# A change to a kernel

A Trainium2 kernel in raw Bass. Each change is traced through the code before it is run; then its result is given, and at the end why.

## The inputs

From the reference program:

~~~python
kernel_name = 'mk_conv_preact_d4_conv_nchw64_r2_4673d9'
~~~

The reference program's inputs, by name, type and shape:

~~~text
x: float32 [8, 32, 128, 128]
L0_conv_conv_w: float32 [32, 32, 3, 3]
L0_conv_conv_b: float32 [32]
L0_conv_bn_gamma: float32 [32]
L0_conv_bn_beta: float32 [32]
L0_conv_filt_x: float32 [1, 1, 3, 3]
L0_conv_filt_y: float32 [1, 1, 3, 3]
L1_conv_weight: float32 [32, 32, 3, 3]
L1_conv_bias: float32 [32]
L1_conv_op_w: float32 [81, 9]
L1_conv_op_b: float32 [81]
L2_conv_gate_w: float32 [1]
L2_conv_gate_b: float32 [1]
L3_conv_w1r: float32 [32, 32, 16, 16]
L3_conv_w1i: float32 [32, 32, 16, 16]
L3_conv_w2r: float32 [32, 32, 16, 16]
L3_conv_w2i: float32 [32, 32, 16, 16]
L3_conv_conv_w: float32 [32, 32, 3, 3]
L3_conv_conv_b: float32 [32]
~~~

## The kernel

This version passes the check below. Parts that the changes do not touch are left out, as marked.

~~~python
from contextlib import ExitStack
import concourse.bass as bass
from concourse import mybir
F32 = mybir.dt.float32
BF16 = mybir.dt.bfloat16
ALU = mybir.AluOpType
ACT = mybir.ActivationFunctionType
AX = mybir.AxisListType
B, C, H, W = 8, 32, 128, 128
P = 128
G = P // C
RB = H // G
PW = W + 2
PLANE = (H + 2) * PW
TAIL = 8
CR = 4
CHUNKS = RB // CR
SPAN = CR * PW
NPX = CR * W
TAPS = 9
STACKS = 3
COMBOS = 21
ITEMS = 2 * COMBOS
MODES = 16
KX = 2 * MODES
BIAS_ROWS = 3
PAIRS = [(0, 0), (1, 0), (2, 0), (0, 1), (1, 1), (0, 2)]
KROWS = BIAS_ROWS + TAPS * len(PAIRS)
GN_EPS = BN_EPS = 1e-5
MAG_EPS = 1e-6
TRING = 6
START = 1
NORM_SLOTS = ((14, 70), (143, 157))
EVAC_CREDIT = 1
TANH_CREDIT = 1
MIX_CREDIT = 2
SLOTS = CHUNKS * COMBOS
BATCH_ITEMS = 2 * SLOTS
# ... lines 39 to 44 stand in the diff
for _name, _n in (("mean", P), ("var", P), ("same_o", P), ("quarter", P), ("eye_o", C), ("dog", 5 * P),
                  ("sobel", 5 * P), ("dft_h", 2 * KX), ("dft_w", 4 * MODES), ("idft_w", W), ("idft_h", 2 * H), ("parts", 3)):
    CONST[_name] = (_at, _at + _n)
    _at += _n
NCONST = _at
def pool_item(i):
# ... lines 51 to 60 left out
class Ticks:
    def __init__(self, eng, sem, base=0):
        self.eng, self.sem, self.base, self.n = eng, sem, base, 0
    def inc(self, ins):
        ins.then_inc(self.sem, 1)
        self.n += 1
        return ins
    def wait(self):
        self.eng.wait_ge(self.sem, START + self.base + self.n)
def four_layers(nc, x, conv0_w, conv0_b, bn_gamma, bn_beta, filt_x, filt_y, conv1_w, mix1_w, conv1_b, op_rows,
                gate_w, gate_b, w1r, w1i, w2r, w2i, conv3_w, conv3_b, consts, out):
# ... lines 72 to 78 stand in the diff
    rows_dram = dram("rows_dram", (B, KROWS - BIAS_ROWS, H * PW), BF16)
    y_dram = dram("y_dram", (B, C, H, W)).ap()
    x1_dram = dram("x1_dram", (B, C, H, W)).ap()
    l1_dram = dram("l1_dram", (B, C, H, W)).ap()
    l3_dram = dram("l3_dram", (B, C, H, W)).ap()
    x3_dram = dram("x3_dram", (B, C, H, W)).ap()
    spec_dram = dram("spec_dram", (KX, C, B * 2 * MODES)).ap()
    def image_rows(t, b):
        flat = t.ap()[bass.ds(b, 1), 0:C * PLANE].rearrange("a (c h w) -> (a h) c w", c=C, w=PW)
        return flat
# ... lines 89 to 91 left out
    with ExitStack() as ctx:
        def sb(name, shape, dt=F32):
            return ctx.enter_context(nc.sbuf_tensor(name, shape, dt))
        def once(name):
            return ctx.enter_context(nc.semaphore(name))
        counted = []
        def sem(name):
            counted.append(once(name))
            return counted[-1]
        xh = sb("xh", [P, C, W])
        xn = sb("xn", [P, C, PW])
        tmp = sb("tmp", [P, C, W])
        ypb = sb("ypb", [P, C * YPW])
        stack = sb("stack", [P, 2, STACKS, G, SPAN])
        cstack = sb("cstack", [3 * C, G, CSPAN])
        norms = sb("norms", [P, 2, G, SPAN], BF16)
        ring = sb("ring", [P, TRING, 2 * NPX])
        lo = sb("lo", [P, 2, NPX])
        lo3 = sb("lo3", [P, NPX])
        sq = sb("sq", [P, NPX])
        k = sb("k", [P, NCONST])
        circ = sb("circ", [P, 8, P])
# ... lines 114 to 124 stand in the diff
        powers = sb("powers", [P, C])
        bagg = sb("bagg", [P, 2])
        bsm = sb("bsm", [P, 8])
        bexp = sb("bexp", [P, 2 * C])
        bn_a = sb("bn_a", [P, C])
# ... lines 130 to 132 left out
        fil = sb("fil", [P, 2 * TAPS])
        f3 = sb("f3", [P, 9])
        f5 = sb("f5", [P, 5, 5])
        gate = sb("gate", [P, 2])
        gate_h = sb("gate_h", [P, 2])
        r2 = sb("r2", [P, W])
        rn = sb("rn", [P, W])
        ra = sb("ra", [P, W])
        rp = sb("rp", [P, 3, PW], BF16)
        gray = sb("gray", [P, W + 4])
        dog = sb("dog", [P, W + 2])
        cs = sb("cs", [P, 3, 2, 4, MODES, B])
        ps = ctx.enter_context(nc.psum_tensor("ps", [P, 8, NPX], F32))
        SUM, SIDE = 4, 6
        yp = ypb[:, :].rearrange("p (c w) -> p c w", c=C)
# ... lines 148 to 155 stand in the diff
        wm = stackf[:, 0:4 * C * 64].rearrange("p (r t o m) -> p r t o m", r=2, t=2, o=C)
        ys = ringf[:, 0:2048].rearrange("p (a b m) -> p a b m", a=8, b=B)
        v2 = stackf[0:KX, 0:C * B * 2 * MODES].rearrange("p (o b m) -> p o b m", o=C, b=B)
        v2b = xn[0:KX, :, :].rearrange("p c w -> p (c w)")[:, 0:C * 2 * MODES].rearrange("p (o m) -> p o m", o=C)
        u = ringf[:, 2048:4096].rearrange("p (m n) -> p m n", m=C // 2)
        xh2 = ypb[:, 0:C * W].rearrange("p (c w) -> p c w", c=C)
        tmp2 = stackf[:, C * B * 2 * MODES:C * B * 2 * MODES + C * W].rearrange("p (c w) -> p c w", c=C)
        def const(name, rows=P):
            a, b = CONST[name]
            return k[0:rows, a:b]
        dogm = const("dog").rearrange("p (a n) -> p a n", a=5)
        sobm = const("sobel").rearrange("p (a n) -> p a n", a=5)
        dftw = const("dft_w").rearrange("p (r n) -> p r n", r=2)
        idftw = const("idft_w")
        class Norm:
            def __init__(self, name):
# ... lines 172 to 183 stand in the diff
            "xh_loaded", "y_loaded", "bn_applied", "relu_done", "c5_mm", "c3_mm", "c3_sq", "c5_used", "c3_used"))
        x1_stored, xn1_stored, norm_sq, norm_sum, norm_root, norm_split, parts_stored, rows_stored = (sem(n) for n in (
            "x1_stored", "xn1_stored", "norm_sq", "norm_sum", "norm_root", "norm_split", "parts_stored", "rows_stored"))
        norm_split_in = sem("norm_split_in")
        stack_loaded, norms_loaded = [sem("stack_loaded0"), sem("stack_loaded1")], [sem("norms_loaded0"), sem("norms_loaded1")]
        spread_mm, tanh_done, prod_dve, prod_pool, mix_mm, sum_evac = (sem(n) for n in (
            "spread_mm", "tanh_done", "prod_dve", "prod_pool", "mix_mm", "sum_evac"))
        l1_stored = [sem("l1_stored0"), sem("l1_stored1")]
        x1_loaded, l1_loaded, x2_done, gray_done, dog_mm, dog_copy, sob_mm, sob_sq, mag_sum, mag_root, att_tanh, gain_done = (sem(n) for n in (
            "x1_loaded", "l1_loaded", "x2_done", "gray_done", "dog_mm", "dog_copy", "sob_mm", "sob_sq", "mag_sum", "mag_root", "att_tanh", "gain_done"))
        att_mul, x3_done, x3_stored, xn3_stored, dfth_mm, dfth_copy, dftw_mm, dftw_copy = (sem(n) for n in (
            "att_mul", "x3_done", "x3_stored", "xn3_stored", "dfth_mm", "dfth_copy", "dftw_mm", "dftw_copy"))
        cstack_loaded, conv3_mm, conv3_evac, l3_stored = sem("cstack_loaded"), sem("conv3_mm"), sem("conv3_evac"), sem("l3_stored")
        wm_loaded, spec_mm, spec_copy, spec_stored, spec_loaded = (once(n) for n in ("wm_loaded", "spec_mm", "spec_copy", "spec_stored", "spec_loaded"))
        x3_loaded, l3_loaded = [sem("x3_loaded0"), sem("x3_loaded1")], [sem("l3_loaded0"), sem("l3_loaded1")]
        slice_done, idfth_mm, idfth_copy, idftw_mm, out_mul, out_done = (sem(n) for n in (
            "slice_done", "idfth_mm", "idfth_copy", "idftw_mm", "out_mul", "out_done"))
        out_stored = [sem("out_stored0"), sem("out_stored1")]
# ... lines 202 to 209 stand in the diff
        LOAD_STACK = 16 * 4 * STACKS
        LOAD_CONV = 16 * 3
        X2_SLOT, NORM2_SLOT, GRAY_SLOT, ATT_SLOT = 14, 18, 31, 42
        NORM3_SLOT, DFT_SLOT = 50, 62
        BN_SLOT, RELU_SLOT, FILT_SLOT, FILT_STEP = 64, 71, 75, 8
# ... lines 215 to 217 left out
        def _(sp):
            def rows_in(tile, image, loaded):
                rows = image.rearrange("a c h w -> (a h) c w")
                for h0 in (0, H // 2):
                    sp.dma_start(tile[h0:h0 + H // 2, :, :], rows[h0:h0 + H // 2]).then_inc(loaded, 16)
            def at(t, b):
                return t[bass.ds(b, 1)]
            def conv_window(dst, src, b, chunk, loaded):
                for dx in range(3):
                    sp.dma_start(dst[C * dx:C * dx + C, :, :], window(src, b, C, chunk * CR * PW + dx, CSPAN)).then_inc(loaded, 16)
            def layer1_chunk(b, chunk):
                par = chunk % 2
                for j in range(4 * STACKS):
                    s, q = divmod(j, 4)
                    dy, dx = divmod(min(j, 8), 3)
                    sp.dma_start(stack[C * q:C * q + C, par, s, :, :],
# ... lines 234 to 283 stand in the diff
                rows_in(xh, at(x, h), xh_loaded)
            def store_x1(h):
                sp.wait_ge(gn1.stats, START + h + 1)
                sp.dma_start(x1_dram[bass.ds(h, 1)].rearrange("a c h w -> (a h) c w"), xh[:, :, :]).then_inc(x1_stored, 16)
            def store_xn1(h):
                sp.wait_ge(gn1.out, START + h + 1)
                sp.dma_start(image_rows(pad1, h)[1:H + 1], xn[:, :, :]).then_inc(xn1_stored, 16)
            def store_norms(h):
                sp.wait_ge(norm_split, START + h + 1)
                own = parts_dram.ap()[bass.ds(h, 1), 0:3 * PLANE].rearrange("a (c h w) -> (a h) c w", c=3, w=PW)
                sp.dma_start(own[1:H + 1], rp[:, :, :]).then_inc(parts_stored, 16)
            def spread_norms(h):
                sp.wait_ge(parts_stored, START + 16 * (h + 1))
                settle(sp)
                shifted = bass.AP(tensor=parts_dram, offset=0, ap=[[3 * PLANE + TAIL, B], [1, 3], [1, 2 * PLANE + 2 * PW + H * PW]])
                for n, (_, part) in enumerate(PAIRS):
                    for dy in range(3):
                        r0 = TAPS * n + 3 * dy
                        first = part * PLANE + dy * PW
                        sp.dma_start(rows_dram.ap()[bass.ds(h, 1), r0:r0 + 3].rearrange("a k n -> (a k) n"),
                                     shifted[bass.ds(h, 1), :, first:first + H * PW].rearrange("a k n -> (a k) n")).then_inc(rows_stored, 16)
# ... lines 305 to 309 left out
            def tail_loads(t, heads):
                for par in range(2):
                    sp.wait_ge(l1_stored[par], START + 16 * HALF * (t + 1))
# ... lines 313 to 317 left out
            def store_x3(t):
                sp.wait_ge(x3_done, START + 4 * (t + 1))
                sp.dma_start(x3_dram[bass.ds(t, 1)].rearrange("a c h w -> (a h) c w"), xh[:, :, :]).then_inc(x3_stored, 16)
            def store_xn3(t):
                sp.wait_ge(gn3.out, START + t + 1)
                sp.dma_start(image_rows(pad3, t)[1:H + 1], xn[:, :, :]).then_inc(xn3_stored, 16)
                sp.dma_start(image_rows(pad3, t)[0:1], xn[H - 1:H, :, :]).then_inc(xn3_stored, 16)
                sp.dma_start(image_rows(pad3, t)[H + 1:H + 2], xn[0:1, :, :]).then_inc(xn3_stored, 16)
            def conv3_chunk(t, chunk):
                if chunk == 0:
                    sp.wait_ge(xn3_stored, START + 48 * (t + 1))
                sp.wait_ge(conv3_mm, START + t * CHUNKS + chunk)
# ... lines 330 to 400 left out
            sp.dma_start(stackf[0:KX, 0:C * B * 2 * MODES], spec_dram.rearrange("x o m -> x (o m)")).then_inc(spec_loaded, 16)
            sp.wait_ge(l3_stored, START + 16 * B * CHUNKS)
            sp.wait_ge(x3_stored, START + 16 * B)
            with sp.Fori(0, B // 2) as i:
                for par, (xt, lt) in enumerate(((xh, tmp), (xh2, tmp2))):
                    sp.wait_ge(out_stored[par], START + 16 * i)
# ... lines 407 to 409 left out
                for par, (xt, lt) in enumerate(((xh, tmp), (xh2, tmp2))):
                    sp.wait_ge(out_done, START + 8 * (2 * i + par + 1))
                    settle(sp)
                    sp.dma_start(out[bass.ds(2 * i + par, 1)].rearrange("a c h w -> (a h) c w"), xt[:, :, :]).then_inc(out_stored[par], 16)
            for par in range(2):
                sp.wait_ge(out_stored[par], START + 16 * B // 2)
        @block.tensor
        def _(pe):
            def group_means(gn, n):
                pe.wait_ge(gn.stats, START + n + 1)
                for half, e in enumerate((1, 4)):
                    m = pe.matmul(ps[:, SIDE, 0:C], const("mean"), st[:, :, e], start=half == 0, stop=half == 1)
                m.then_inc(gn.mean, 1)
            def group_vars(gn, n):
                pe.wait_ge(gn.dev, START + n + 1)
# ... lines 425 to 434 stand in the diff
                    m.then_inc(done, 1)
# ... lines 436 to 454 stand in the diff
            pe.matmul(ps[:, 1, 0:2 * C], const("quarter"), bexp[:, :], start=True, stop=True).then_inc(bn_mat, 1)
            pe.wait_ge(filt_ready, 1)
            pe.wait_ge(op_ready, 1)
            pe.wait_ge(bn_ready, 1)
            def filter5(h, n, d0, d1):
# ... lines 460 to 466 left out
            def filter3(h, n, d0, d1, after):
# ... lines 468 to 471 left out
                for d in range(d0, d1):
                    m = pe.matmul(ps[:, SIDE + 1, :], circ[:, 5 + d, :], yp[:, 4 * n:4 * n + 4, 4 - d:4 - d + W], start=d == 0, stop=d == 2)
                if d1 == 3:
                    m.then_inc(c3_mm, 1)
            def conv3_chunk(t, chunk, dy, head):
                if dy == 0:
                    pe.wait_ge(cstack_loaded, START + LOAD_CONV * (t * CHUNKS + chunk + 1))
# ... lines 479 to 485 stand in the diff
                    m = pe.matmul(ps[:, SIDE + 1, 0:W], dogm[:, d, :], gray[:, d:d + W], start=d == 0, stop=d == 4)
                m.then_inc(dog_mm, 1)
            def sobel(t):
                pe.wait_ge(dog_copy, START + t + 1)
                for n, d in enumerate((0, 2)):
# ... lines 491 to 494 left out
            def dft_rows(t, n):
# ... lines 496 to 498 left out
                for c in range(QC * n, QC * n + QC):
                    at = 2 * KX * (c % QC)
                    m = pe.matmul(ps[:, SIDE, at:at + 2 * KX], xn[:, c, 1:W + 1], const("dft_h"), start=True, stop=True)
                m.then_inc(dfth_mm, 1)
            def dft_columns(t):
                pe.wait_ge(dfth_copy, START + 4 * (t + 1))
                for half in range(2):
                    for xx in range(4):
                        for q in range(4):
                            for r in range(2):
                                at = (4 * half + xx) * 2 * MODES
# ... lines 510 to 545 left out
            def layer1(b, tail, head):
                def spread(b, c, halves=(0, 1)):
                    chunk, s = divmod(c, COMBOS)
                    par = chunk % 2
# ... lines 550 to 559 left out
                def mix(c):
                    chunk, s = divmod(c, COMBOS)
                    par = chunk % 2
# ... lines 563 to 610 left out
            pe.wait_ge(sum_evac, START + EVAC_CREDIT + B * CHUNKS)
# ... lines 612 to 616 left out
            with pe.Fori(0, B) as b:
# ... lines 618 to 628 left out
                for half in range(2):
                    pe.wait_ge(idfth_copy, START + 2 * b + half + 1)
# ... lines 631 to 634 left out
                    for c in range(16 * half, 16 * half + 16):
                        rows, at = slice(2 * C * (c % 2), 2 * C * (c % 2) + 2 * C), W * (c % 16 // 4)
                        m = pe.matmul(ps[:, 4 + c % 4, at:at + W], u[rows, c // 2, :], idftw[rows, :], start=True, stop=True)
                    m.then_inc(idftw_mm, 1)
        @block.scalar
        def _(act):
            def rows_of(image, b, chunk):
# ... lines 642 to 656 stand in the diff
            def relu(h, q):
                act.wait_ge(bn_applied, START + 4 * h + q + 1)
                c0 = QC * q
                nc.scalar.activation(yp[:, c0:c0 + QC, 4:YPW], tmp[:, c0:c0 + QC, :], ACT.Relu)
                nc.scalar.activation(yp[:, c0:c0 + QC, 0:4], tmp[:, c0:c0 + QC, W - 4:W], ACT.Relu).then_inc(relu_done, 1)
            def gradient(h, n):
                act.wait_ge(c3_mm, START + 8 * h + n + 1)
                act.wait_ge(c3_used, START + 8 * h + n)
                nc.scalar.activation(sq[:, :], ps[:, SIDE + 1, :], ACT.Square).then_inc(c3_sq, 1)
            def squares(h, q):
                act.wait_ge(gn1.out, START + h + 1)
                nc.scalar.activation(tmp[:, QC * q:QC * q + QC, :], xn[:, QC * q:QC * q + QC, 1:W + 1], ACT.Square).then_inc(norm_sq, 1)
# ... lines 669 to 681 left out
            def conv3_out(t, chunk):
                act.wait_ge(conv3_mm, START + t * CHUNKS + chunk + 1)
                act.wait_ge(l3_stored, START + 16 * (t * CHUNKS + chunk))
                nc.scalar.activation(lo3[:, :], ps[:, SIDE + 1, :], ACT.Identity, bias=bias[:, 2:3]).then_inc(conv3_evac, 1)
                act.wait_ge(conv3_evac, START + t * CHUNKS + chunk + 1)
                act.dma_start(rows_of(l3_dram, t, chunk), lo3[:, :]).then_inc(l3_stored, 16)
            def tail_steps(t, c):
# ... lines 689 to 692 left out
                if c == GRAY_SLOT + 6:
                    act.wait_ge(dog_mm, START + t + 1)
                    nc.scalar.copy(dog[:, 1:W + 1], ps[:, SIDE + 1, 0:W]).then_inc(dog_copy, 1)
                if c == GRAY_SLOT + 8:
                    act.wait_ge(sob_mm, START + t + 1)
                    nc.scalar.activation(r2[:, :], ps[:, SIDE, 0:W], ACT.Square)
                    nc.scalar.activation(rn[:, :], ps[:, SIDE + 1, 0:W], ACT.Square).then_inc(sob_sq, 1)
# ... lines 700 to 717 left out
            def layer1(b, tail, head):
                def sum_out(b, chunk):
                    par = chunk % 2
# ... lines 721 to 752 left out
            for n in range(8):
                src = ps[:, n // 2, 256 * (n % 2):256 * (n % 2) + 256].rearrange("p (y r b) -> p b r y", y=MODES, r=2)
                nc.scalar.copy(ys[:, n, :, :].rearrange("p b (r y) -> p b r y", r=2), src).then_inc(spec_copy, 1)
            act.wait_ge(spec_loaded, 16)
            act.wait_ge(spec_copy, 8)
            with act.Fori(0, B) as b:
                act.wait_ge(idfth_mm, START + 2 * b)
                nc.scalar.copy(v2b, v2[:, :, bass.ds(b, 1), :].rearrange("p o b m -> p (o b) m")).then_inc(slice_done, 1)
                for half in range(2):
                    act.wait_ge(idfth_mm, START + 2 * b + half + 1)
# ... lines 763 to 766 left out
        def product(eng, b, n):
            chunk, s, half = n // ITEMS, n % ITEMS // 2, n % 2
            par = chunk % 2
            eng.wait_ge(tanh_done, START + TANH_CREDIT + b * BATCH_ITEMS + n + 1)
            eng.wait_ge(stack_loaded[par], START + LOAD_STACK * (b * HALF + chunk // 2 + 1))
# ... lines 772 to 775 left out
        def _(pool):
            for s in counted:
                pool.sem_inc(s, START)
            for s, credit in ((conv0_evac, EVAC_CREDIT), (conv0_stat, EVAC_CREDIT), (sum_evac, EVAC_CREDIT),
                              (tanh_done, TANH_CREDIT), (mix_mm, MIX_CREDIT)):
                pool.sem_inc(s, credit)
# ... lines 782 to 796 stand in the diff
                for n in range(BATCH_ITEMS):
                    if pool_item(n):
                        product(nc.gpsimd, b, n).then_inc(prod_pool, 1)
        @block.vector
        def _(dve):
            def quarter(tile, q):
                return tile[:, QC * q:QC * q + QC, :]
            def group_stats(gn, q):
                for c in range(QC * q, QC * q + QC):
                    m = nc.vector.bn_stats(st[:, c, :], xh[:, c, :])
                if q == 3:
                    m.then_inc(gn.stats, 1)
            def group_deviations(gn, n, t):
                dve.wait_ge(gn.mean, START + n + 1)
                t.inc(nc.vector.tensor_copy(mu[:, :], ps[:, SIDE, 0:C]))
                t.wait()
                for e, at in enumerate((1, 4)):
                    t.inc(nc.vector.tensor_tensor(dev2[:, :, e], st[:, :, at], mu[:, :], ALU.subtract))
                t.wait()
                t.inc(nc.vector.tensor_tensor(dev2[:, :, :], dev2[:, :, :], dev2[:, :, :], ALU.mult))
                t.wait()
                for e, at in enumerate((2, 5)):
                    m = nc.vector.scalar_tensor_tensor(out=dev[:, :, e], in0=dev2[:, :, e], scalar=float(W // 2), in1=st[:, :, at],
                                                       op0=ALU.mult, op1=ALU.add)
                m.then_inc(gn.dev, 1)
            GN_TICKS = 4
# ... lines 823 to 918 stand in the diff
            t.wait()
            dve.wait_ge(bn_dev, 1)
            t.inc(nc.vector.tensor_tensor(bsm[:, 3:4], bagg[:, 0:1], bsm[:, 2:3], ALU.subtract))
            t.wait()
            t.inc(nc.vector.tensor_tensor(bsm[:, 4:5], bsm[:, 3:4], bsm[:, 3:4], ALU.mult))
            t.wait()
            t.inc(nc.vector.tensor_tensor(bsm[:, 5:6], bsm[:, 4:5], bagg[:, 1:2], ALU.add))
            t.wait()
            nc.vector.tensor_scalar(bexp[:, 0:C], const("eye_o"), bsm[:, 2:3], None, ALU.mult)
            nc.vector.tensor_scalar(bexp[:, C:2 * C], const("eye_o"), bsm[:, 5:6], None, ALU.mult).then_inc(bn_dev, 1)
            dve.wait_ge(bn_mat, 2)
            t.inc(nc.vector.tensor_copy(bn_m[:, :], ps[:, 1, 0:2 * C]))
            nc.vector.tensor_scalar(sd[:, :], ps[:, 1, C:2 * C], BN_EPS, None, ALU.add).then_inc(bn_var, 1)
            dve.wait_ge(bn_sd, 1)
            t.inc(nc.vector.tensor_tensor(bn_a[:, :], rstd[:, :], gam[:, 0:C], ALU.mult))
            t.wait()
            t.inc(nc.vector.tensor_tensor(bn_b[:, :], bn_m[:, 0:C], bn_a[:, :], ALU.mult))
            t.wait()
            t.inc(nc.vector.tensor_tensor(bn_b[:, :], gam[:, C:2 * C], bn_b[:, :], ALU.subtract))
            t.wait()
# ... lines 939 to 942 left out
            def head_steps(h, c, t, first=False):
# ... lines 944 to 951 left out
                if 0 <= n < 8 and part == 5:
# ... lines 953 to 956 left out
                    nc.vector.tensor_tensor(xs, xs, ps[:, SIDE, :], ALU.add).then_inc(c5_used, 1)
                n, part = divmod(c - FILT_SLOT - FILT_STEP, FILT_STEP)
                if 0 <= n < 8 and part == 0:
# ... lines 960 to 962 left out
                    nc.vector.tensor_tensor(xs, xs, sq[:, :], ALU.add).then_inc(c3_used, 1)
# ... lines 964 to 1106 left out
def _constants():
    import numpy as np
    k = np.zeros((P, NCONST + 5 * P), np.float64)
    def put(name, a):
        lo, hi = CONST[name]
# ... lines 1112 to 1139 left out
def kernel(**inputs):
# ... lines 1141 to 1146 left out
    op_rows = np.zeros((KROWS, COMBOS, 4, C), np.float32)
# ... lines 1148 to 1163 left out
        "conv1_b": tile4(v["L1_conv_bias"]), "op_rows": op_rows.reshape(KROWS, COMBOS * P),
        "gate_w": v["L2_conv_gate_w"], "gate_b": v["L2_conv_gate_b"],
        "w1r": v["L3_conv_w1r"], "w1i": v["L3_conv_w1i"], "w2r": v["L3_conv_w2r"], "w2i": v["L3_conv_w2i"],
        "conv3_w": _by_column(v["L3_conv_conv_w"]), "conv3_b": tile4(v["L3_conv_conv_b"]), "consts": _constants(),
# ... lines 1168 to 1178 left out
~~~

## The check

Each version is built for the chip and then run in the instruction-level simulator with its race detector on. The run must end, and the outputs must be finite and agree with the reference within bounds. A version can fail by a data race, a semaphore race, a deadlock, NaN or inf, wrong values, a read of memory that it has not written, or a refusal by the build. The simulator fills memory that was never written with NaN and refuses most reads of bytes that still belong to an earlier tile.

## Change 1, to the kernel above

~~~diff
--- before.py
+++ after.py
@@ -39,6 +39,8 @@
 LEAD = 2
 QC = C // 4
 CSPAN = (CR + 2) * PW
+XROWS = RB + 2
+HALVES = 2
 YPW = W + 4
 CONST = {}
 _at = 0
@@ -72,7 +74,6 @@
     def dram(name, shape, dt=F32):
         return nc.dram_tensor(name, shape, dt, kind="Internal")
     PADDED = C * PLANE + TAIL
-    pad0 = dram("pad0", (B, PADDED))
     pad1 = dram("pad1", (B, PADDED))
     pad3 = dram("pad3", (B, PADDED))
     parts_dram = dram("parts_dram", (B, 3 * PLANE + TAIL), BF16)
@@ -114,11 +115,14 @@
         opw = sb("opw", [P, COMBOS, P], BF16)
         w_mix = sb("w_mix", [P, COMBOS, C])
         w_conv1 = sb("w_conv1", [P, STACKS, C])
-        w_conv = sb("w_conv", [3 * C, 2, 3, C])
+        w_conv = sb("w_conv", [3 * C, 3, C])
         bias = sb("bias", [P, 3])
         st = sb("st", [P, C, 6])
         dev = sb("dev", [P, C, 2])
         dev2 = sb("dev2", [P, C, 2])
+        agg0 = sb("agg0", [P, 2])
+        col0 = sb("col0", [P, 4])
+        w_conv0 = sb("w_conv0", [P, 3, 3, C])
         mu = sb("mu", [P, C])
         sd = sb("sd", [P, C])
         rstd = sb("rstd", [P, C])
@@ -148,8 +152,12 @@
         z = ypb[:, 0:C * 2 * KX].rearrange("p (c r x) -> p c r x", c=C, r=2)
         stackf = stack[:, :, :, :, :].rearrange("p a s g n -> p (a s g n)")
         ringf = ring[:, :, :].rearrange("p a n -> p (a n)")
-        stack0 = [stackf[0:3 * C, G * CSPAN * n:G * CSPAN * (n + 1)].rearrange("p (g n) -> p g n", g=G) for n in range(4)]
-        op_in = stackf[0:KROWS, 0:COMBOS * P]
+        xf = xn[:, :, :].rearrange("p c w -> p (c w)")
+        raw = [t[:, :, :].rearrange("p c w -> p (c w)") for t in (xh, tmp)]
+        halo = xf[:, COMBOS * P:COMBOS * P + 4 * W].rearrange("p (a e w) -> p a e w", a=2, e=2)
+        xpad = [stackf[:, XROWS * PW * n:XROWS * PW * (n + 1)].rearrange("p (r w) -> p r w", w=PW) for n in range(2)]
+        ylo = ypb[:, 0:2 * G * NPX].rearrange("p (a g n) -> p a g n", a=2, g=G)
+        op_in = xf[0:KROWS, 0:COMBOS * P]
         shift = ringf[:, 4096:4096 + 5 * P].rearrange("p (a n) -> p a n", a=5)
         bst = ringf[:, 5120:5120 + B * CHUNKS * 6].rearrange("p (n s) -> p n s", s=6)
         op_rest = ringf[0:KROWS, 0:COMBOS * P]
@@ -172,12 +180,12 @@
                 self.stats, self.mean, self.dev, self.var, self.shifted, self.root, self.out = (
                     sem(f"{name}_{s}") for s in ("stats", "mean", "dev", "var", "shifted", "root", "out"))
         gn0, gn1, gn2, gn3 = Norm("gn0"), Norm("gn1"), Norm("gn2"), Norm("gn3")
-        const_loaded, par_loaded, zero_ready, init_done, op_ready, filt_ready = (once(n) for n in (
-            "const_loaded", "par_loaded", "zero_ready", "init_done", "op_ready", "filt_ready"))
+        const_loaded, par_loaded, zero_ready, init_done, op_ready, filt_ready, w0_loaded = (once(n) for n in (
+            "const_loaded", "par_loaded", "zero_ready", "init_done", "op_ready", "filt_ready", "w0_loaded"))
         border_done = sem("border_done")
         step0, head_step, tail_step = sem("step0"), sem("head_step"), sem("tail_step")
-        x_loaded, xn0_stored, conv0_mm, conv0_evac, conv0_stat = (sem(n) for n in ("x_loaded", "xn0_stored", "conv0_mm", "conv0_evac", "conv0_stat"))
-        stack0_loaded = [sem(f"stack0_loaded{n}") for n in range(4)]
+        conv0_mm, conv0_evac, conv0_stat = (sem(n) for n in ("conv0_mm", "conv0_evac", "conv0_stat"))
+        x_loaded = [sem("x_loaded0"), sem("x_loaded1")]
         y_stored = [sem("y_stored0"), sem("y_stored1")]
         bn_dev, bn_mat, bn_var, bn_sd, bn_ready = (once(n) for n in ("bn_dev", "bn_mat", "bn_var", "bn_sd", "bn_ready"))
         xh_loaded, y_loaded, bn_applied, relu_done, c5_mm, c3_mm, c3_sq, c5_used, c3_used = (sem(n) for n in (
@@ -202,8 +210,9 @@
         def settle(eng):
             eng.nop(nofuse=True)
         block = ctx.enter_context(nc.Block())
-        PARS = 14
-        BORDERS = (2 * (2 * 2 + 1) + 4) * B
+        PARS = 13
+        W0_PARS = 3 * G
+        BORDERS = (2 * (2 + 1) + 3) * B
         HALF = CHUNKS // 2
         pool_items = sum(pool_item(n) for n in range(BATCH_ITEMS))
         dve_items = BATCH_ITEMS - pool_items
@@ -234,50 +243,42 @@
                                  window(pad1, b, C, (chunk * CR + dy) * PW + dx, SPAN)).then_inc(stack_loaded[par], 16)
                 rows = rows_dram.ap()[bass.ds(b, 1)].rearrange("a k (g n) -> (a k) g n", g=G)
                 sp.dma_start(norms[BIAS_ROWS:KROWS, par, :, :], rows[:, :, chunk * SPAN:chunk * SPAN + SPAN]).then_inc(norms_loaded[par], 16)
+            def x_in(b):
+                own = x[bass.ds(b, 1)].rearrange("a c (g r) w -> (a g) c (r w)", g=G)
+                rows = x[bass.ds(b, 1)].rearrange("a c (g r) w -> (a g) c r w", g=G)
+                sp.dma_start(raw[b % 2], own).then_inc(x_loaded[b % 2], 16)
+                sp.dma_start(halo[C:P, b % 2, 0, :], rows[0:G - 1, :, RB - 1, :]).then_inc(x_loaded[b % 2], 16)
+                sp.dma_start(halo[0:P - C, b % 2, 1, :], rows[1:G, :, 0, :]).then_inc(x_loaded[b % 2], 16)
             sp.dma_start(k[:, :], consts[:, 0:NCONST]).then_inc(const_loaded, 16)
+            sp.wait_ge(zero_ready, 1)
+            x_in(0)
+            for q in range(G):
+                for dx in range(3):
+                    sp.dma_start(w_conv0[C * q:C * q + C, :, dx, :], conv0_w[C * dx:C * dx + C, :, :]).then_inc(w0_loaded, 16)
+            x_in(1)
             sp.dma_start(ringf[:, 4096:4096 + 5 * P], consts[:, NCONST:NCONST + 5 * P]).then_inc(const_loaded, 16)
-            for dst, src in ((op_in, op_rows), (w_mix[:, :, :], mix1_w), (w_conv[:, 0, :, :], conv0_w), (w_conv1[:, :, :], conv1_w),
-                             (w_conv[:, 1, :, :], conv3_w), (bias[:, 0:1], conv0_b), (bias[:, 1:2], conv1_b), (bias[:, 2:3], conv3_b),
+            for dst, src in ((op_in, op_rows), (w_mix[:, :, :], mix1_w), (w_conv1[:, :, :], conv1_w),
+                             (w_conv[:, :, :], conv3_w), (bias[:, 0:1], conv0_b), (bias[:, 1:2], conv1_b), (bias[:, 2:3], conv3_b),
                              (gam[:, 0:C], bn_gamma.partition_broadcast(P)), (gam[:, C:2 * C], bn_beta.partition_broadcast(P)),
                              (fil[:, 0:TAPS], filt_x.partition_broadcast(P)), (fil[:, TAPS:], filt_y.partition_broadcast(P)),
                              (gate[:, 0:1], gate_w.partition_broadcast(P)), (gate[:, 1:2], gate_b.partition_broadcast(P))):
                 sp.dma_start(dst, src).then_inc(par_loaded, 16)
-            rows_in(xh, at(x, 0), x_loaded)
-            sp.wait_ge(zero_ready, 1)
             for b in range(B):
                 for row in (0, H + 1):
                     for c0, n in ((0, W), (W, PW - W)):
-                        for pad in (pad0, pad1):
-                            sp.dma_start(image_rows(pad, b)[row, :, c0:c0 + n], tmp[0:C, 0, 0:n]).then_inc(border_done, 16)
+                        sp.dma_start(image_rows(pad1, b)[row, :, c0:c0 + n], gray[0:C, 0:n]).then_inc(border_done, 16)
                     sp.dma_start(bass.AP(tensor=parts_dram, offset=b * (3 * PLANE + TAIL) + row * PW, ap=[[PLANE, 3], [1, PW]]),
                                  rp[0:3, 0, :]).then_inc(border_done, 16)
-                for pad in (pad0, pad1, pad3):
-                    sp.dma_start(pad.ap()[b:b + 1, C * PLANE:PADDED], tmp[0:1, 0, 0:TAIL]).then_inc(border_done, 16)
+                for pad in (pad1, pad3):
+                    sp.dma_start(pad.ap()[b:b + 1, C * PLANE:PADDED], gray[0:1, 0:TAIL]).then_inc(border_done, 16)
                 sp.dma_start(parts_dram.ap()[b:b + 1, 3 * PLANE:], rp[0:1, 0, 0:TAIL]).then_inc(border_done, 16)
+            for b in range(2, B):
+                sp.wait_ge(gn0.out, START + b - 1)
+                x_in(b)
             sp.wait_ge(border_done, START + 16 * BORDERS)
             sp.wait_ge(op_ready, 1)
-            def store_padded0(b):
-                sp.wait_ge(gn0.out, START + b + 1)
-                sp.dma_start(image_rows(pad0, b)[1:H + 1], xn[:, :, :]).then_inc(xn0_stored, 16)
-            def pass1(b, last):
-                sp.wait_ge(xn0_stored, START + 16 * (b + 1))
-                settle(sp)
-                for chunk in range(CHUNKS):
-                    if chunk < 4:
-                        sp.wait_ge(conv0_mm, START + b * CHUNKS)
-                    else:
-                        sp.wait_ge(conv0_mm, START + b * CHUNKS + chunk - 3)
-                    conv_window(stack0[chunk % 4], pad0, b, chunk, stack0_loaded[chunk % 4])
-                    if chunk == 3 and not last:
-                        rows_in(xh, at(x, b + 1), x_loaded)
-                if not last:
-                    store_padded0(b + 1)
-            store_padded0(0)
-            with sp.Fori(0, B - 1) as b:
-                pass1(b, False)
-            pass1(B - 1, True)
             for par in range(2):
-                sp.wait_ge(y_stored[par], START + 16 * B * HALF)
+                sp.wait_ge(y_stored[par], START + 16 * B)
             def load_y(h):
                 rows_in(tmp, at(y_dram, h), y_loaded)
             def load_x(h):
@@ -425,10 +426,10 @@
                 for half in range(2):
                     m = pe.matmul(ps[:, SIDE, 0:C], const("var"), dev[:, :, half], start=half == 0, stop=half == 1)
                 m.then_inc(gn.var, 1)
-            def conv(layer, tile, bank, done, rows=(0, 1, 2)):
+            def conv(tile, bank, done, rows=(0, 1, 2)):
                 for dy in rows:
                     for g in range(G):
-                        m = pe.matmul(ps[C * g:C * g + C, bank, :], w_conv[:, layer, dy, :],
+                        m = pe.matmul(ps[C * g:C * g + C, bank, :], w_conv[:, dy, :],
                                       tile[:, g, dy * PW:(dy + CR) * PW].rearrange("p (r w) -> p r w", w=PW)[:, :, 0:W],
                                       start=dy == 0, stop=dy == 2)
                 if rows[-1] == 2:
@@ -436,19 +437,31 @@
             pe.wait_ge(const_loaded, 32)
             pe.wait_ge(par_loaded, 16 * PARS)
             pe.wait_ge(init_done, 1)
-            def pass1(b, last):
-                for chunk in range(CHUNKS):
-                    pe.wait_ge(stack0_loaded[chunk % 4], START + LOAD_CONV * (2 * b + chunk // 4 + 1))
-                    pe.wait_ge(conv0_evac, START + b * CHUNKS + chunk)
-                    conv(0, stack0[chunk % 4], SUM + chunk % 2, conv0_mm)
-                    if chunk == 4 and not last:
-                        group_means(gn0, b + 1)
-                        group_vars(gn0, b + 1)
-            group_means(gn0, 0)
-            group_vars(gn0, 0)
-            with pe.Fori(0, B - 1) as b:
-                pass1(b, False)
-            pass1(B - 1, True)
+            def image_means(b):
+                pe.wait_ge(gn0.stats, START + b + 1)
+                pe.wait_ge(conv0_evac, START + EVAC_CREDIT + 2 * (b - 1))
+                pe.matmul(ps[:, 4, 0:1], const("same_o"), agg0[:, 0:1], start=True, stop=True).then_inc(gn0.mean, 1)
+                pe.wait_ge(gn0.dev, START + b + 1)
+                pe.matmul(ps[:, 5, 0:1], const("same_o"), col0[:, 2:3], start=True, stop=True).then_inc(gn0.var, 1)
+            def conv0(b, half):
+                pe.wait_ge(gn0.out, START + b + 1)
+                pe.wait_ge(conv0_evac, START + EVAC_CREDIT + 2 * b + half - 1)
+                for tap in range(TAPS):
+                    dy, dx = divmod(tap, 3)
+                    for j in range(4):
+                        r = 4 * CR * half + CR * j + dy
+                        for g in range(G):
+                            m = pe.matmul(ps[C * j:C * j + C, 4 * half + g, :], w_conv0[C * g:C * g + C, dy, dx, :],
+                                          xpad[b % 2][C * g:C * g + C, r:r + CR, dx:dx + W], start=tap == 0, stop=tap == TAPS - 1)
+                m.then_inc(conv0_mm, 1)
+            pe.wait_ge(w0_loaded, 16 * W0_PARS)
+            image_means(0)
+            for b in range(B):
+                conv0(b, 0)
+                if b + 1 < B:
+                    image_means(b + 1)
+                    pe.wait_ge(gn0.shifted, START + b + 2)
+                conv0(b, 1)
             pe.wait_ge(bn_dev, 1)
             pe.matmul(ps[:, 0, 0:1], const("same_o"), bagg[:, 0:1], start=True, stop=True).then_inc(bn_mat, 1)
             pe.wait_ge(bn_dev, 2)
@@ -479,7 +492,7 @@
                     if head is not None:
                         pe.wait_ge(c3_sq, START + 8 * head + chunk)
                     pe.wait_ge(conv3_evac, START + t * CHUNKS + chunk)
-                conv(1, cstack, SIDE + 1, conv3_mm, (dy,))
+                conv(cstack, SIDE + 1, conv3_mm, (dy,))
             def blur(t):
                 pe.wait_ge(gray_done, START + 4 * (t + 1))
                 for d in range(5):
@@ -642,15 +655,19 @@
                 return image[bass.ds(b, 1)].rearrange("a c (g r) w -> g (a c) (r w)", g=G)[:, :, chunk * NPX:chunk * NPX + NPX]
             act.wait_ge(par_loaded, 16 * PARS)
             act.wait_ge(init_done, 1)
-            with act.Fori(0, B) as b:
-                for chunk in range(CHUNKS):
-                    par = chunk % 2
-                    act.wait_ge(conv0_mm, START + b * CHUNKS + chunk + 1)
-                    act.wait_ge(y_stored[par], START + 16 * (b * HALF + chunk // 2))
-                    act.wait_ge(conv0_stat, START + b * CHUNKS + chunk)
-                    nc.scalar.activation(lo[:, par, :], ps[:, SUM + par, :], ACT.Identity, bias=bias[:, 0:1]).then_inc(conv0_evac, 1)
-                    act.wait_ge(conv0_evac, START + EVAC_CREDIT + b * CHUNKS + chunk + 1)
-                    act.dma_start(rows_of(y_dram, b, chunk), lo[:, par, :]).then_inc(y_stored[par], 16)
+            for b in range(B):
+                for half in range(HALVES):
+                    act.wait_ge(conv0_mm, START + 2 * b + half + 1)
+                    act.wait_ge(y_stored[half], START + 16 * b)
+                    act.wait_ge(conv0_stat, START + EVAC_CREDIT + 2 * b + half - 1)
+                    for n in range(2):
+                        m = nc.scalar.activation(ylo[:, half, 2 * n:2 * n + 2, :].rearrange("p g n -> p (g n)"),
+                                                 ps[:, 4 * half + 2 * n:4 * half + 2 * n + 2, :].rearrange("p a n -> p (a n)"),
+                                                 ACT.Identity, bias=bias[:, 0:1])
+                    m.then_inc(conv0_evac, 1)
+                    act.wait_ge(conv0_evac, START + EVAC_CREDIT + 2 * b + half + 1)
+                    bands = y_dram[b].rearrange("c (g e j r) w -> e j c g (r w)", g=G, e=HALVES, j=4)
+                    act.dma_start(bands[half], ylo[:, half, :, :]).then_inc(y_stored[half], 16)
             def group_root(gn, n):
                 act.wait_ge(gn.shifted, START + n + 1)
                 nc.scalar.activation(rstd[:, :], sd[:, :], ACT.Sqrt).then_inc(gn.root, 1)
@@ -782,15 +799,9 @@
             nc.gpsimd.memset(powers[:, :], -0.5)
             nc.gpsimd.memset(bsm[:, 6:7], 0.0).then_inc(init_done, 1)
             pool.wait_ge(init_done, 1)
-            def group_root(gn, n):
-                pool.wait_ge(gn.shifted, START + n + 1)
-                nc.gpsimd.tensor_tensor(rstd[:, :], sd[:, :], powers[:, :], ALU.pow).then_inc(gn.root, 1)
-            def pass1(b, last):
-                if not last:
-                    group_root(gn0, b + 1)
-            group_root(gn0, 0)
-            with pool.Fori(0, B - 1) as b:
-                pass1(b, False)
+            for b in range(B):
+                pool.wait_ge(gn0.shifted, START + b + 1)
+                nc.gpsimd.tensor_tensor(col0[:, 3:4], col0[:, 3:4], powers[:, 0:1], ALU.pow).then_inc(gn0.root, 1)
             pool.wait_ge(bn_var, 1)
             nc.gpsimd.tensor_tensor(rstd[:, :], sd[:, :], powers[:, :], ALU.pow).then_inc(bn_sd, 1)
             with pool.Fori(0, B) as b:
@@ -823,96 +834,117 @@
             def group_shift(gn, n):
                 dve.wait_ge(gn.var, START + n + 1)
                 nc.vector.tensor_scalar(sd[:, :], ps[:, SIDE, 0:C], GN_EPS, None, ALU.add).then_inc(gn.shifted, 1)
-            def normalise(gn, n, q, t=None):
+            def normalise(gn, n, q, t):
                 if q == 0:
                     dve.wait_ge(gn.root, START + n + 1)
-                    if t is not None:
-                        t.inc(nc.vector.reciprocal(rstd[:, :], rstd[:, :]))
-                        t.wait()
+                    t.inc(nc.vector.reciprocal(rstd[:, :], rstd[:, :]))
+                    t.wait()
                 for c in range(QC * q, QC * q + QC):
                     m = nc.vector.tensor_scalar(xn[:, c, 1:W + 1], xh[:, c, :], mu[:, c:c + 1], rstd[:, c:c + 1], ALU.subtract, ALU.mult)
                 return m
-            nc.vector.memset(tmp[:, 0, :], 0.0)
+            nc.vector.memset(gray[:, :], 0.0)
+            nc.vector.memset(halo, 0.0)
             nc.vector.memset(rp[:, :, :], 0.0).then_inc(zero_ready, 1)
-            nc.vector.memset(xn[:, :, :], 0.0)
-            nc.vector.memset(norms[:, :, :, :], 1.0)
-            nc.vector.memset(gray[:, :], 0.0)
+            for n in range(2):
+                nc.vector.memset(xpad[n][:, :, 0:1], 0.0)
+                nc.vector.memset(xpad[n][:, :, PW - 1:PW], 0.0)
             nc.vector.memset(dog[:, :], 0.0)
             t = Ticks(dve, step0)
-            t.inc(nc.vector.memset(opw[:, :, :], 0.0))
-            t.wait()
+            def image_norm(b):
+                par = b % 2
+                dve.wait_ge(x_loaded[par], START + 48 * (b // 2 + 1))
+                for n in range(8):
+                    m = nc.vector.bn_stats(st[:, n, :], raw[par][:, NPX * n:NPX * n + NPX])
+                t.inc(m)
+                t.wait()
+                nc.vector.bn_aggr(agg0[:, :], st[:, 0:8, :].rearrange("p n s -> p (n s)")).then_inc(gn0.stats, 1)
+                dve.wait_ge(gn0.mean, START + b + 1)
+                t.inc(nc.vector.tensor_copy(col0[:, 0:1], ps[:, 4, 0:1]))
+                t.wait()
+                t.inc(nc.vector.tensor_tensor(col0[:, 1:2], agg0[:, 0:1], col0[:, 0:1], ALU.subtract))
+                t.wait()
+                nc.vector.scalar_tensor_tensor(out=col0[:, 2:3], in0=col0[:, 1:2], scalar=col0[:, 1:2], in1=agg0[:, 1:2],
+                                               op0=ALU.mult, op1=ALU.add).then_inc(gn0.dev, 1)
+                dve.wait_ge(gn0.var, START + b + 1)
+                nc.vector.tensor_scalar(col0[:, 3:4], ps[:, 5, 0:1], GN_EPS, None, ALU.add).then_inc(gn0.shifted, 1)
+                dve.wait_ge(gn0.root, START + b + 1)
+                if b >= 2:
+                    dve.wait_ge(conv0_mm, START + 2 * (b - 1))
+                nc.vector.tensor_scalar(xpad[par][:, 1:RB + 1, 1:W + 1], raw[par].rearrange("p (r w) -> p r w", w=W),
+                                        col0[:, 0:1], col0[:, 3:4], ALU.subtract, ALU.mult)
+                t.inc(nc.vector.tensor_scalar(xpad[par][:, 0:XROWS:XROWS - 1, 1:W + 1], halo[:, par, :, :],
+                                              col0[:, 0:1], col0[:, 3:4], ALU.subtract, ALU.mult))
+                t.wait()
+                nc.vector.memset(xpad[par][0:C, 0, 1:W + 1], 0.0)
+                nc.vector.memset(xpad[par][P - C:P, XROWS - 1, 1:W + 1], 0.0).then_inc(gn0.out, 1)
+            def image_stats(b):
+                for half in range(HALVES):
+                    dve.wait_ge(conv0_evac, START + EVAC_CREDIT + 2 * b + half + 1)
+                    for g in range(G):
+                        m = nc.vector.bn_stats(bst[:, (HALVES * b + half) * G + g, :], ylo[:, half, g, :])
+                    m.then_inc(conv0_stat, 1)
+            def operator_rows():
+                nc.vector.memset(norms[:, :, :, :], 1.0)
+                t.inc(nc.vector.memset(opw[:, :, :], 0.0))
+                t.wait()
+                dve.wait_ge(par_loaded, 16 * PARS)
+                nc.vector.tensor_scalar(gate_h[:, :], gate[:, :], 0.5, None, ALU.mult)
+                parts = const("parts", KROWS)
+                opf = opw[0:KROWS, :, :].rearrange("p s n -> p (s n)")
+                t.inc(nc.vector.tensor_copy(opf, op_in))
+                t.wait()
+                t.inc(nc.vector.tensor_tensor(op_in, op_in, opf, ALU.subtract))
+                t.wait()
+                t.inc(nc.vector.tensor_scalar(op_rest, opf, parts[:, 0:1], None, ALU.mult))
+                t.wait()
+                t.inc(nc.vector.tensor_copy(opf, op_in))
+                t.wait()
+                t.inc(nc.vector.tensor_tensor(op_in, op_in, opf, ALU.subtract))
+                t.inc(nc.vector.scalar_tensor_tensor(out=op_rest, in0=opf, scalar=parts[:, 1:2], in1=op_rest, op0=ALU.mult, op1=ALU.add))
+                t.wait()
+                t.inc(nc.vector.scalar_tensor_tensor(out=opf, in0=op_in, scalar=parts[:, 2:3], in1=op_rest, op0=ALU.mult, op1=ALU.add))
+                t.wait()
+                nc.vector.memset(bsm[:, 1:2], 0.0).then_inc(op_ready, 1)
+            def second_filter():
+                t.inc(nc.vector.tensor_tensor(f3[:, :], fil[:, 0:TAPS], fil[:, TAPS:], ALU.subtract))
+                t.inc(nc.vector.memset(f5[:, :, :], 0.0))
+                t.wait()
+                t.inc(nc.vector.memset(f5[:, 0, 0:1], 1.0))
+                t.wait()
+                for f in range(2):
+                    fv = fil[:, TAPS * f:TAPS * f + TAPS].rearrange("p (a b) -> p a b", a=3)
+                    for a in range(3):
+                        for c in range(3):
+                            t.inc(nc.vector.scalar_tensor_tensor(out=f5[:, a:a + 3, c:c + 3], in0=fv, scalar=fv[:, a, c:c + 1],
+                                                                 in1=f5[:, a:a + 3, c:c + 3], op0=ALU.mult, op1=ALU.add))
+                            t.wait()
+            def circulants(taps):
+                for d in taps:
+                    for a in range(5 if d < 5 else 3):
+                        s = f5[:, a, d:d + 1] if d < 5 else f3[:, 3 * a + d - 5:3 * a + d - 4]
+                        if a == 0:
+                            t.inc(nc.vector.tensor_scalar(circ[:, d, :], shift[:, a, :], s, None, ALU.mult))
+                        else:
+                            t.inc(nc.vector.scalar_tensor_tensor(out=circ[:, d, :], in0=shift[:, a, :], scalar=s, in1=circ[:, d, :],
+                                                                 op0=ALU.mult, op1=ALU.add))
+                        t.wait()
+                if 7 in taps:
+                    nc.vector.memset(ra[:, :], 0.0).then_inc(filt_ready, 1)
             dve.wait_ge(const_loaded, 32)
-            dve.wait_ge(par_loaded, 16 * PARS)
-            nc.vector.tensor_scalar(gate_h[:, :], gate[:, :], 0.5, None, ALU.mult)
-            parts = const("parts", KROWS)
-            opf = opw[0:KROWS, :, :].rearrange("p s n -> p (s n)")
-            t.inc(nc.vector.tensor_copy(opf, op_in))
-            t.wait()
-            t.inc(nc.vector.tensor_tensor(op_in, op_in, opf, ALU.subtract))
-            t.wait()
-            t.inc(nc.vector.tensor_scalar(op_rest, opf, parts[:, 0:1], None, ALU.mult))
-            t.wait()
-            t.inc(nc.vector.tensor_copy(opf, op_in))
-            t.wait()
-            t.inc(nc.vector.tensor_tensor(op_in, op_in, opf, ALU.subtract))
-            t.inc(nc.vector.scalar_tensor_tensor(out=op_rest, in0=opf, scalar=parts[:, 1:2], in1=op_rest, op0=ALU.mult, op1=ALU.add))
-            t.wait()
-            t.inc(nc.vector.scalar_tensor_tensor(out=opf, in0=op_in, scalar=parts[:, 2:3], in1=op_rest, op0=ALU.mult, op1=ALU.add))
-            t.wait()
-            nc.vector.memset(bsm[:, 1:2], 0.0).then_inc(op_ready, 1)
-            t.inc(nc.vector.tensor_tensor(f3[:, :], fil[:, 0:TAPS], fil[:, TAPS:], ALU.subtract))
-            t.inc(nc.vector.memset(f5[:, :, :], 0.0))
-            t.wait()
-            t.inc(nc.vector.memset(f5[:, 0, 0:1], 1.0))
-            t.wait()
-            for f in range(2):
-                fv = fil[:, TAPS * f:TAPS * f + TAPS].rearrange("p (a b) -> p a b", a=3)
-                for a in range(3):
-                    for c in range(3):
-                        t.inc(nc.vector.scalar_tensor_tensor(out=f5[:, a:a + 3, c:c + 3], in0=fv, scalar=fv[:, a, c:c + 1],
-                                                             in1=f5[:, a:a + 3, c:c + 3], op0=ALU.mult, op1=ALU.add))
-                        t.wait()
-            for d in range(8):
-                for a in range(5 if d < 5 else 3):
-                    s = f5[:, a, d:d + 1] if d < 5 else f3[:, 3 * a + d - 5:3 * a + d - 4]
-                    if a == 0:
-                        t.inc(nc.vector.tensor_scalar(circ[:, d, :], shift[:, a, :], s, None, ALU.mult))
-                    else:
-                        t.inc(nc.vector.scalar_tensor_tensor(out=circ[:, d, :], in0=shift[:, a, :], scalar=s, in1=circ[:, d, :],
-                                                             op0=ALU.mult, op1=ALU.add))
-                    t.wait()
-            nc.vector.memset(ra[:, :], 0.0).then_inc(filt_ready, 1)
+            image_norm(0)
+            for b in range(B):
+                if b + 1 < B:
+                    image_norm(b + 1)
+                image_stats(b)
+                if b == 1:
+                    operator_rows()
+                if b == 2:
+                    second_filter()
+                if b in (3, 4, 5, 6):
+                    circulants((2 * b - 6, 2 * b - 5))
             n0 = t.n
-            def pass1_norm(b, chunk, t):
-                if chunk < 4:
-                    if chunk == 0:
-                        dve.wait_ge(x_loaded, START + 32 * (b + 1))
-                    group_stats(gn0, chunk)
-                if chunk == 4:
-                    group_deviations(gn0, b, t)
-                    group_shift(gn0, b)
-                if chunk == 5:
-                    dve.wait_ge(xn0_stored, START + 16 * b)
-                    for q in range(4):
-                        m = normalise(gn0, b, q)
-                    m.then_inc(gn0.out, 1)
-            def pass1(b, last):
-                t = Ticks(dve, step0, n0 + GN_TICKS * (b + 1))
-                for chunk in range(CHUNKS):
-                    if not last:
-                        pass1_norm(b + 1, chunk, t)
-                    dve.wait_ge(conv0_evac, START + EVAC_CREDIT + b * CHUNKS + chunk + 1)
-                    nc.vector.bn_stats(bst[:, bass.ds(b * CHUNKS + chunk, 1), :].rearrange("p a s -> p (a s)"),
-                                       lo[:, chunk % 2, :]).then_inc(conv0_stat, 1)
             t = Ticks(dve, step0, n0)
-            for chunk in range(CHUNKS):
-                pass1_norm(0, chunk, t)
-            with dve.Fori(0, B - 1) as b:
-                pass1(b, False)
-            pass1(B - 1, True)
-            n0 += GN_TICKS * B
-            t = Ticks(dve, step0, n0)
-            dve.wait_ge(conv0_stat, START + EVAC_CREDIT + B * CHUNKS)
+            dve.wait_ge(conv0_stat, START + EVAC_CREDIT + B * HALVES)
             nc.vector.bn_aggr(bagg[:, :], bst[:, :, :].rearrange("p a s -> p (a s)")).then_inc(bn_dev, 1)
             dve.wait_ge(bn_mat, 1)
             t.inc(nc.vector.tensor_copy(bsm[:, 2:3], ps[:, 0, 0:1]))
~~~

### Trace

1. Hunks in order.
 - Constants: XROWS=34, HALVES=2.
 - DRAM: `pad0` goes.
 - SBUF: `w_conv` loses a layer axis; `agg0`, `col0`, `w_conv0` are added.
 - Aliases: `halo` and `op_in` in `xn`, `raw` in `xh`/`tmp`, `xpad` in `stack`, `ylo` in `ypb`.
 - Semaphores: `w0_loaded`, two `x_loaded`; `xn0_stored` and `stack0_loaded` go. PARS 13, W0_PARS 12, new BORDERS.
 - SP: `x_in`, border source `gray`, pass 1 gone.
 - PE: `image_means`, `conv0` over banks 0-7. ACT: evacuation by halves. Pool: pow on one column.
 - DVE: `image_norm`, `image_stats`, operator and filter setup moved into the image loop; `memset(xn)` removed.

2. SBUF space, near the limit, in 4-byte words. xh 4096, xn 4160, tmp 4096, ypb 4224, stack 12480, cstack 3120, norms 2080, ring 6144, lo 1024, lo3 and sq 1024, k 2339, circ 1024: 45811. opw 1344, w_mix 672, w_conv1 96, w_conv 96, bias 3: 48022. st, dev, dev2 320, agg0 2, col0 4, w_conv0 288: 48636. mu, sd, rstd, powers 128, bagg to bn_a 106, the three unprinted ones (bn_b, bn_m, gam by their uses) 160, filters and gates 56: 49086. r2, rn, ra 384, rp 195, gray and dog 262, cs 3072: 52999 words, 211996 bytes. About 208 KiB is usable, leaving about 800. Rounding each odd size to 64 bytes costs about 676, so it still fits.

3. Alias extents. `xpad` ends at 2*34*130 = 8840 of 12480. `halo` is 2688..3200 of 4160, clear of `op_in` 0..2688. `ylo` takes 4096 of 4224. `bst` index tops out at (14+1)*4+3 = 63 of 64, at ring 5120..5504, clear of `shift` (to 4736) and `op_rest` (to 2688).

4. Counts. The parameter list has 13 entries. `w0_loaded` gets 4*3 DMAs. Borders per image: 2*(2+1)+3 = 9, matching BORDERS. Each `x_in` gives 3*16 = 48, matching `START + 48 * (b // 2 + 1)`.

5. Can `x_in` overwrite a live input? For b=2, `sp.wait_ge(gn0.out, START + b - 1)` needs one image finished, image 0, whose last reads of `raw[0]` and `halo` precede the counted memset. For b=7 it needs image 5. Parity semaphores never hold two images in flight. The unloaded halo edges come from `memset(halo, 0.0)`, ahead of `zero_ready`, and SP waits for that before `x_in(0)`.

6. Statistics. Partition is 32g+c. Eight `bn_stats` of 512 cover 4096; `t.wait()` precedes `bn_aggr`. `same_o` averages partitions of one channel, as its use on `bagg` shows. Then `col0[:, 2:3]` = dev*dev+var, averaged, plus eps, raised to -0.5 by Pool. Each DVE read-after-write has a tick or goes through `gn0.mean`, `gn0.var` or `gn0.root`. The Trainium skill warns that the DRAIN after every DVE op does not protect a same-engine scalar operand; here `gn0.root` and an earlier `t.wait()` do.

7. Is every byte of `xpad` written? Columns 0 and 129 by the early memsets, rows 1-32 from `raw`, rows 0 and 33 from the slice 0:34:33 (two rows), then outer edges zeroed after `t.wait()`. Reuse for b=2 waits `conv0_mm` START+2, both halves of image 0; b=7 waits 12, through image 5.

8. Convolution mapping. Tap (dy,dx) uses `w_conv0[..., dy, dx, :]`, loaded from partition block dx, the old order. Output row is 32g+16*half+4j+r; the store view `c (g e j r) w -> e j c g (r w)` gives partition (j c) and free (g, rw), the layout of `ylo`. Shapes 4x32x4x512 and 128x4x512 hold equal elements in equal order.

9. PSUM tiles. The Trainium skill says different row tiles must not write one bank at once, while column tiles may. Row tile g writes only bank 4*half+g; j picks the column tile at 0/32/64/96. Each bank and quadrant holds a single group, started at tap 0, so no start clears another sum. Operands start at 32g on both sides, a legal row tile.

10. Do `image_means` in banks 4 and 5 collide? `image_means(1)` follows `conv0(0,0)`, which writes banks 0-3. `image_means(2)` waits evac START+1+2, so image 0's banks 4-7 are emptied; `image_means(7)` waits 12, images 0-5. Before `conv0(b,1)`, `gn0.shifted` START+b+2 shows DVE has read bank 5, and `gn0.dev` already covered bank 4. ACT may meanwhile read banks 0-3, which are other banks.

11. Evacuation. For (b,half), PE waits 2b+half-1 evacuations past the credit: the same half of b-1. ACT waits `y_stored[half]` START+16b and `conv0_stat` 2b+half-1, so both readers of `ylo[half]` are done. Its own `conv0_evac` wait precedes the DMA. Final counts: 16 stats and 16*8 per store semaphore. Pool's credits precede `init_done`, which PE and ACT wait for.

12. Does a cycle exist? DVE runs norm(0), norm(1), stats(0), norm(2), stats(1). norm(1) needs means(1), after conv0(0,0), after `gn0.out` of 0. stats(0) needs conv0(0,1), which needs only shifted(1). norm(2) needs means(2), after conv0(1,0) and image 0's evacuations. ACT's (1,0) needs stats(0), already issued. The last trip, stats(7), needs conv0(7,1) with no norm ahead. Pool's eight pow steps follow the same chain.

13. Moved setup. `norms` and `opw` are set before `op_ready`, which PE and SP wait for. Taps (0,1) to (6,7) at b=3..6 cover all eight, and 7 raises `filt_ready`. `par_loaded` is waited for before `fil` is read. Tick base: `n0 = t.n` includes all these increments.

14. Removed `memset(xn)`. `store_xn1` writes `xn[:, :, :]` with border columns 0 and 129. Who zeroes them now? Printed `normalise` writes only 1:W+1. `store_xn3` wraps rows H-1 and 0 into pad3, so layer 3 appears circular and its columns in the shared `xn` would hold wrapped values. gn1 of a later image runs after that gn3, so a single early memset could not have sufficed; a re-zeroing in the left-out lines is implied. Whether it also covers the first image is not printed.

15. Later aliases. `load_y` into `tmp`, the stack loads and relu into `ypb` all follow SP's wait on both `y_stored`, hence after every `conv0`, store and stat. `gray` stays zero past `border_done`.

16. No printed line gives a failure. The riskiest new access is `image_means` in banks shared with half 1, closed by the `conv0_evac` and `gn0.shifted` waits. The residual doubt is the border columns of `xn` for the first image. The forecast is a pass.

Verdict before the run: it passes the check (chance of passing: 77 in 100).

### Result

The version passed the check. It also gave the right result on a Trainium2 chip.

## Why change 1 passed

A near version failed with a semaphore race:

~~~text
SemaphoreRace: DVE (I-20723) waits for semaphore $139 x_loaded >= 49, which can be met by SP (I-54) (incremented it to 16), Pool (I-19928) (incremented it to 17), SP (I-55) (incremented it to 33), SP (I-56) (incremented it to 49) and also by SP (I-56) (incremented it to 49), SP (I-69) (incremented it to 65), SP (I-70) (incremented it to 81), SP (I-71) (incremented it to 97): on hardware the wait may pass after either.
~~~

From that version to this one:

~~~diff
--- before.py
+++ after.py
@@ -185,5 +185,6 @@
         border_done = sem("border_done")
         step0, head_step, tail_step = sem("step0"), sem("head_step"), sem("tail_step")
-        x_loaded, conv0_mm, conv0_evac, conv0_stat = (sem(n) for n in ("x_loaded", "conv0_mm", "conv0_evac", "conv0_stat"))
+        conv0_mm, conv0_evac, conv0_stat = (sem(n) for n in ("conv0_mm", "conv0_evac", "conv0_stat"))
+        x_loaded = [sem("x_loaded0"), sem("x_loaded1")]
         y_stored = [sem("y_stored0"), sem("y_stored1")]
         bn_dev, bn_mat, bn_var, bn_sd, bn_ready = (once(n) for n in ("bn_dev", "bn_mat", "bn_var", "bn_sd", "bn_ready"))
@@ -246,7 +247,7 @@
                 own = x[bass.ds(b, 1)].rearrange("a c (g r) w -> (a g) c (r w)", g=G)
                 rows = x[bass.ds(b, 1)].rearrange("a c (g r) w -> (a g) c r w", g=G)
-                sp.dma_start(raw[b % 2], own).then_inc(x_loaded, 16)
-                sp.dma_start(halo[C:P, b % 2, 0, :], rows[0:G - 1, :, RB - 1, :]).then_inc(x_loaded, 16)
-                sp.dma_start(halo[0:P - C, b % 2, 1, :], rows[1:G, :, 0, :]).then_inc(x_loaded, 16)
+                sp.dma_start(raw[b % 2], own).then_inc(x_loaded[b % 2], 16)
+                sp.dma_start(halo[C:P, b % 2, 0, :], rows[0:G - 1, :, RB - 1, :]).then_inc(x_loaded[b % 2], 16)
+                sp.dma_start(halo[0:P - C, b % 2, 1, :], rows[1:G, :, 0, :]).then_inc(x_loaded[b % 2], 16)
             sp.dma_start(k[:, :], consts[:, 0:NCONST]).then_inc(const_loaded, 16)
             sp.wait_ge(zero_ready, 1)
@@ -659,5 +660,5 @@
                     act.wait_ge(conv0_mm, START + 2 * b + half + 1)
                     act.wait_ge(y_stored[half], START + 16 * b)
-                    act.wait_ge(conv0_stat, START + EVAC_CREDIT + 2 * b + half - 2)
+                    act.wait_ge(conv0_stat, START + EVAC_CREDIT + 2 * b + half - 1)
                     for n in range(2):
                         m = nc.scalar.activation(ylo[:, half, 2 * n:2 * n + 2, :].rearrange("p g n -> p (g n)"),
@@ -852,5 +853,5 @@
             def image_norm(b):
                 par = b % 2
-                dve.wait_ge(x_loaded, START + 48 * (b + 1))
+                dve.wait_ge(x_loaded[par], START + 48 * (b // 2 + 1))
                 for n in range(8):
                     m = nc.vector.bn_stats(st[:, n, :], raw[par][:, NPX * n:NPX * n + NPX])
~~~

The easiest place to break was the loading of two images ahead. SP issues `x_in(0)` and then, with only the `w_conv0` loads between, `x_in(1)`, so six transfers can be in flight together. The near version counted all of them on one `x_loaded`, and DVE waited for `START + 48 * (b + 1)`, which is 49 for image 0.

Its message says that 49 can be met by SP I-54, Pool I-19928, I-55 and I-56, and also by increments of I-56 and I-69 to I-71, which carry the count to 97. The later three are likely `x_in(1)`. Image 1's completions could thus fill image 0's count while `raw[0]` or its `halo` rows were still landing.

The rule stands in the message, and the Trainium skill's page on DMA gives the mechanism: engines finish independently, so two DMAs in flight on one semaphore can satisfy a wait early.

This version uses `x_loaded[b % 2]` and waits for `START + 48 * (b // 2 + 1)`. A second image on the same semaphore is issued only after `sp.wait_ge(gn0.out, START + b - 1)`: for b=2 that is 2, reached once image 0 is normalised, hence after its load wait. Each wait then has one set of increments that can meet it. The diff also raises ACT's wait on `conv0_stat` by one, so that the same half's `bn_stats` of image b-1 is done before `ylo[half]` is overwritten; the message does not report that line.

The trace in hindsight. The forecast was right. Steps 4 and 5 decided it: 3 transfers of 16 make the 48 in the wait, and "Parity semaphores never hold two images in flight" is true by the `gn0.out` wait. One step is false in a detail: step 15 says that SP's wait on both `y_stored` comes after every stat, but a store follows only `conv0_evac`, so image 7's `bn_stats` reads of `ylo` may still be running. They are covered by DVE's own wait on `conv0_stat` for `START + EVAC_CREDIT + B * HALVES`, which precedes the batch-norm values that `relu` depends on through `bn_applied`. Step 16 called `image_means` the riskiest access; the near run shows the load semaphore was where a close variant failed. Step 14 rested on left-out lines: the border columns of `xn` after `memset(xn)` was removed. The pass settles that no NaN or wrong value followed, not which line zeroes them. Step 2's 676 bytes of rounding and the three unprinted buffers were a guess; the build accepted the space.

To carry over. When loads are issued one image ahead, check that each wait counts a semaphore whose possible increments belong to one image, and that the next increments of that semaphore are ordered after the earlier image's wait or after the increments which that wait counted.
